# A change to a kernel

A Trainium2 kernel in Tile for eight cores. Each change is traced through the code before it is run; then its result is given, and at the end why.

## The inputs

From the reference program:

~~~python
kernel_name = 'mk_seq_postln_d1_jaxref_r4_9938ad'
~~~

The reference program's inputs, by name, type and shape, before any split over the cores:

~~~text
L0_attn_x: bfloat16 [8, 1024, 256]
L0_attn_w_qkv: bfloat16 [256, 768]
L0_attn_w_out: bfloat16 [256, 256]
L0_ffn_fc1_A: bfloat16 [64, 256, 64]
L0_ffn_fc1_B: bfloat16 [64, 64, 1024]
L0_ffn_fc2_A: bfloat16 [64, 1024, 64]
L0_ffn_fc2_B: bfloat16 [64, 64, 256]
L0_ffn_fc1_logits: bfloat16 [64]
L0_ffn_fc2_logits: bfloat16 [64]
~~~

## The kernel

This version passes the check below.

~~~python
import contextlib
import numpy as np
import ml_dtypes
import concourse.bass as bass
from concourse import mybir
from concourse.libnrt import PhysicalAddress, get_dma_mask_from_physical, logical_to_physical_core_id
F32 = mybir.dt.float32
BF = mybir.dt.bfloat16
U32 = mybir.dt.uint32
ALU = mybir.AluOpType
ACTF = mybir.ActivationFunctionType
AX = mybir.AxisListType
P = 128
NT = 8
D = 256
H = 16
HD = 16
FF = 1024
NR = 8
ALL = ("core_a", "core_b", "hbm")
def input_shard_spec():
    return {
        "L0_attn_x": (ALL, None, None),
        "L0_ffn_fc1_A": (None, "core_a", None),
        "L0_ffn_fc1_B": (None, None, ("core_b", "hbm")),
        "L0_ffn_fc2_A": (None, ALL, None),
    }
C_COS, C_SIN, C_ID, C_CAUSAL, C_BLK = 0, 128, 256, 384, 512
C_END = 512 + 136
K_IOTA, K_LT, K_RQ, K_I, K_ONE, K_NH = 0, 128, 192, 193, 194, 322
K_END = 323
def _tables():
    scale = float(HD ** (-0.25))
    half = HD // 2
    inv = (1.0 / np.float32(10000.0) ** (np.arange(half, dtype=np.float32) / np.float32(half))).astype(np.float32)
    fr = np.arange(NT * P, dtype=np.float32)[:, None] * inv[None, :]
    cos = np.cos(fr).astype(np.float32) * scale
    sin = np.sin(fr).astype(np.float32) * scale
    bt = np.zeros((P, C_END), np.float32)
    for t in range(NT):
        c, s = cos[t * P:(t + 1) * P], sin[t * P:(t + 1) * P]
        bt[:, C_COS + t * 16:C_COS + t * 16 + 16] = np.concatenate([c, c], 1)
        bt[:, C_SIN + t * 16:C_SIN + t * 16 + 16] = np.concatenate([-s, s], 1)
    bt[:, C_ID:C_ID + P] = np.eye(P)
    j, i = np.meshgrid(np.arange(P), np.arange(P), indexing="ij")
    bt[:, C_CAUSAL:C_CAUSAL + P] = (i >= j)
    for h in range(8):
        bt[h * 16:(h + 1) * 16, C_BLK + h * 17:C_BLK + (h + 1) * 17] = 1.0
    ft = np.zeros((P, K_END), np.float32)
    ft[:, K_IOTA:K_IOTA + P] = (np.arange(P) % 32)[None, :]
    ii = np.arange(P)
    ft[:, K_LT:K_LT + 64] = (np.arange(64)[None, :] < ii[:, None])
    ft[:, K_RQ] = ii // 32
    ft[:, K_I] = ii
    ft[:, K_ONE:K_ONE + P] = 1.0
    ft[:, K_NH] = -0.5
    return bt.astype(ml_dtypes.bfloat16), ft
def send(cc, arm, sem, every, cols, src):
    lg = arm.logical
    r = lg % NR
    phys = [logical_to_physical_core_id(lg - r + k, arm.node_id_4, trn_type="TRN2") for k in range(NR)]
    masks = [get_dma_mask_from_physical(p, phys[0]) for p in phys]
    dst = PhysicalAddress.from_phys(phys[0])
    cc.remote_dma(every[:, r, cols], src, remote_sem=sem, pid=dst.pnc, routing_id=dst.rid, dma_engine_mask=masks[r])
    if r == 0:
        cc.wait_inc(sem, sum(m.bit_count() for m in masks), acquire=[every[:, :, cols]])
def kernel(tc, ins, outs):
    nc = tc.nc
    x_d, wqkv_d, wout_d = ins["L0_attn_x"], ins["L0_attn_w_qkv"], ins["L0_attn_w_out"]
    a1_d, b1_d = ins["L0_ffn_fc1_A"], ins["L0_ffn_fc1_B"]
    a2_d, b2_d = ins["L0_ffn_fc2_A"], ins["L0_ffn_fc2_B"]
    lg = [ins["L0_ffn_fc1_logits"], ins["L0_ffn_fc2_logits"]]
    out = outs[0]
    bt_np, ft_np = _tables()
    bt_d = nc.inline_tensor(bt_np, name="ktab_bf")
    ft_d = nc.inline_tensor(ft_np, name="ktab_f32")
    ENG = mybir.EngineType
    CH = [list(range(NR))]
    with (
        tc.sbuf_pool(name="pers", bufs=1) as pp,
        tc.sbuf_pool(name="work", bufs=3) as wp,
        tc.psum_pool(name="ps", bufs=1) as ps,
        contextlib.ExitStack() as es,
    ):
        es.enter_context(tc.manual_schedule(engines={ENG.PE, ENG.Activation, ENG.DVE, ENG.Pool}))
        def S(shape, dt=F32, name="s_ps"):
            return ps.tile(shape, dt, name=name, tag="S", bufs=4)
        def Y(shape, dt=F32, name="y_ps"):
            return ps.tile(shape, dt, name=name, tag="Y", bufs=2)
        def O(shape, dt=F32, name="o_ps"):
            return ps.tile(shape, dt, name=name, tag="O", bufs=1)
        lrow = pp.tile([64, 2, 64], BF, name="lrow")
        lcolb = pp.tile([64, 2], BF, name="lcolb")
        ft = pp.tile([P, K_END], F32, name="ft")
        bt = pp.tile([P, C_END], BF, name="bt")
        x_sb = pp.tile([P, NT, D], BF, name="x_sb")
        wqkv = pp.tile([P, 2, 768], BF, name="wqkv")
        wout = pp.tile([P, 2, D], BF, name="wout")
        xv = x_d[0].rearrange("(t p) d -> p t d", p=P)
        nc.scalar.dma_start(out=bt[:], in_=bt_d[:, :])
        nc.sync.dma_start(out=x_sb[:, 0:2], in_=xv[:, 0:2])
        nc.scalar.dma_start(out=wqkv[:], in_=wqkv_d.rearrange("(a p) n -> p a n", p=P))
        for s in range(2):
            nc.sync.dma_start(out=lrow[:, s, :], in_=lg[s].rearrange("(o k) -> o k", o=1).to_broadcast([64, 64]))
            nc.sync.dma_start(out=lcolb[:, s:s + 1], in_=lg[s].rearrange("(k o) -> k o", o=1))
        nc.scalar.dma_start(out=ft[:], in_=ft_d[:, :])
        nc.sync.dma_start(out=x_sb[:, 2:8], in_=xv[:, 2:8])
        nc.sync.dma_start(out=wout[:], in_=wout_d.rearrange("(a p) n -> p a n", p=P))
        ident = bt[:, C_ID:C_ID + P]
        causal = bt[:, C_CAUSAL:C_CAUSAL + P]
        every = pp.tile([P, NR, NT * D], BF, name="every")
        vaug = pp.tile([P, NT, H, 17], BF, name="vaug")
        qx = [pp.tile([P, 2, D], BF, name=f"qx{i}") for i in range(3)]
        nc.gpsimd.memset(vaug[:, :, :, 16:17], 1.0)
        for q in qx:
            nc.gpsimd.memset(q[:], 0.0)
        nc.vector.memset(every[:, 0:3], 0.0)
        nc.gpsimd.memset(every[:, 3:6], 0.0)
        for r in (6, 7):
            nc.scalar.copy(out=every[:, r], in_=every[:, 0])
        xT = pp.tile([P, 2, NT, P], BF, name="xT")
        qT = pp.tile([P, 2, 2, NT, P], BF, name="qT")
        kT = pp.tile([P, 2, NT, P], BF, name="kT")
        ktok = pp.tile([P, NT, D], BF, name="ktok")
        def xtr(t0, n):
            for t in range(t0, t0 + n):
                xt_ps = Y([P, 2, P], BF, name="xt_ps")
                for a in range(2):
                    nc.tensor.transpose(xt_ps[:, a, :], x_sb[:, t, a * P:(a + 1) * P], ident)
                if t % 2 == 0:
                    nc.vector.tensor_copy(out=xT[:, :, t, :], in_=xt_ps[:])
                else:
                    nc.scalar.copy(out=xT[:, :, t, :], in_=xt_ps[:])
        lcol = pp.tile([64, 2], F32, name="lcol")
        nmax = pp.tile([64, 2], F32, name="nmax")
        gt = pp.tile([64, 2], F32, name="gt")
        eq = pp.tile([64, 2], F32, name="eq")
        rank = pp.tile([64, 2], F32, name="rank")
        ee = pp.tile([64, 2, 2], F32, name="ee")
        esel = pp.tile([64, 2], F32, name="esel")
        junk = pp.tile([64, 4, 64], F32, name="junk")
        perm = pp.tile([64, 2, P], F32, name="perm")
        widx = []
        def topk_a():
            nc.vector.tensor_copy(out=lcol[:], in_=lcolb[:])
            nc.vector.tensor_reduce(out=nmax[:], in_=lrow[:], axis=AX.X, op=ALU.max, negate=True)
            for s in range(2):
                nc.scalar.activation(out=ee[:, s, 1:2], in_=lcol[:, s:s + 1], func=ACTF.Exp, bias=nmax[:, s:s + 1])
                nc.vector.tensor_copy(out=ee[:, s, 0:1], in_=ft[0:64, K_I:K_I + 1])
                nc.vector.tensor_scalar(out=junk[:, s], in0=lrow[:, s, :], scalar1=lcol[:, s:s + 1], scalar2=None,
                                        op0=ALU.is_gt, op1=ALU.add, accum_out=gt[:, s:s + 1])
                nc.vector.scalar_tensor_tensor(out=junk[:, 2 + s], in0=lrow[:, s, :], scalar=lcol[:, s:s + 1],
                                               in1=ft[0:64, K_LT:K_LT + 64], op0=ALU.is_equal, op1=ALU.mult,
                                               accum_out=eq[:, s:s + 1])
            nc.vector.tensor_tensor(out=rank[:], in0=gt[:], in1=eq[:], op=ALU.add)
            for s in range(2):
                nc.vector.tensor_scalar(out=perm[:, s, :], in0=ft[0:64, K_IOTA:K_IOTA + P], scalar1=rank[:, s:s + 1],
                                        scalar2=None, op0=ALU.is_equal)
                nc.vector.scalar_tensor_tensor(out=esel[:, s:s + 1], in0=rank[:, s:s + 1], scalar=31.5,
                                               in1=ee[:, s, 1:2], op0=ALU.is_lt, op1=ALU.mult)
        def topk_b():
            pi = O([P, 2, 4], name="pi")
            for s in range(2):
                nc.tensor.matmul(pi[:, s, 0:2], lhsT=perm[:, s, :], rhs=ee[:, s, :], start=True, stop=True)
            for s in range(2):
                nc.tensor.matmul(pi[:, s, 2:3], lhsT=ft[0:64, K_ONE:K_ONE + P], rhs=esel[:, s:s + 1], start=True,
                                 stop=True)
            for s in range(2):
                idxa = pp.tile([32, 1], U32, name=f"idxa{s}")
                idxb = pp.tile([P, 1], U32, name=f"idxb{s}")
                rs = pp.tile([P, 1], F32, name=f"rs{s}")
                w = pp.tile([P, 1], F32, name=f"w{s}")
                nc.vector.tensor_copy(out=idxa[:], in_=pi[0:32, s, 0:1])
                nc.vector.tensor_scalar(out=idxb[:], in0=pi[:, s, 0:1], scalar1=4.0, scalar2=ft[:, K_RQ:K_RQ + 1],
                                        op0=ALU.mult, op1=ALU.add)
                nc.vector.reciprocal(out=rs[:], in_=pi[:, s, 2:3])
                nc.vector.tensor_tensor(out=w[:], in0=pi[:, s, 1:2], in1=rs[:], op=ALU.mult)
                widx.append((idxa, idxb, w))
        abig, bbig = [], []
        RUN = 8192 - 48
        def gathers():
            for s, (ad, bd) in enumerate(((a1_d, b1_d), (a2_d, b2_d))):
                idxa, idxb, w = widx[s]
                ab = pp.tile([P, 8192], BF, name=f"ab{s}")
                bb = pp.tile([P, 16, 256], BF, name=f"bb{s}")
                for rq in range(4):
                    nc.gpsimd.indirect_dma_start(
                        out=ab[32 * rq:32 * rq + 32, 0:RUN], out_offset=None,
                        in_=ad.rearrange("k d r -> k (d r)"),
                        in_offset=bass.IndirectOffsetOnAxis(ap=idxa[:, 0:1], axis=0),
                        element_offset=rq * 16)
                nc.gpsimd.indirect_dma_start(
                    out=bb[:].rearrange("p a b -> p (a b)"), out_offset=None,
                    in_=bd.rearrange("k (q r) f -> (k q) (r f)", q=4),
                    in_offset=bass.IndirectOffsetOnAxis(ap=idxb[:, 0:1], axis=0))
                abig.append(ab)
                bbig.append(bb)
        tmp = {}
        def qkv(t):
            qk_ps = S([P, 512], name="qk_ps")
            v_ps = Y([P, 256], name="v_ps")
            for a in range(2):
                nc.tensor.matmul(qk_ps[:], lhsT=xT[:, a, t, :], rhs=wqkv[:, a, 0:512], start=(a == 0), stop=(a == 1))
            for a in range(2):
                nc.tensor.matmul(v_ps[:], lhsT=xT[:, a, t, :], rhs=wqkv[:, a, 512:768], start=(a == 0), stop=(a == 1))
            tmp["qkv", t] = (qk_ps, v_ps)
        def evac(t):
            qk_ps, v_ps = tmp.pop(("qkv", t))
            qk = wp.tile([P, 512], BF, name="qk")
            nc.scalar.copy(out=qk[:], in_=qk_ps[:])
            nc.scalar.copy(out=vaug[:, t, :, 0:16], in_=v_ps[:].rearrange("p (h e) -> p h e", h=H))
            tmp["qk", t] = qk
        def rope(t, pool_add):
            qk = tmp.pop(("qk", t))
            ta = wp.tile([P, 512], BF, name="ta")
            tb = wp.tile([P, 512], BF, name="tb")
            cosv = bt[:, C_COS + t * 16:C_COS + t * 16 + 16].unsqueeze(1).to_broadcast([P, 32, 16])
            nc.vector.tensor_tensor(out=ta[:].rearrange("p (h e) -> p h e", e=16),
                                    in0=qk[:].rearrange("p (h e) -> p h e", e=16), in1=cosv, op=ALU.mult)
            qk4 = qk[:].rearrange("p (h u e) -> p h u e", u=2, e=8)
            tb4 = tb[:].rearrange("p (h u e) -> p h u e", u=2, e=8)
            for u in range(2):
                sv = bt[:, C_SIN + t * 16 + u * 8:C_SIN + t * 16 + u * 8 + 8].unsqueeze(1).to_broadcast([P, 32, 8])
                nc.vector.tensor_tensor(out=tb4[:, :, u, :], in0=qk4[:, :, 1 - u, :], in1=sv, op=ALU.mult)
            tt = wp.tile([P, 512], BF, name="tt")
            (nc.gpsimd if pool_add else nc.vector).tensor_tensor(out=tt[:], in0=ta[:], in1=tb[:], op=ALU.add)
            tmp["tt", t] = tt
        def expo(t):
            tt = tmp["tt", t]
            te = wp.tile([P, 512], BF, name="te")
            nc.scalar.activation(out=te[:], in_=tt[:], func=ACTF.Exp)
            tmp["te", t] = te
        def elu(t):
            tt, te = tmp.pop(("tt", t)), tmp.pop(("te", t))
            t1 = wp.tile([P, 512], BF, name="t1")
            nc.vector.tensor_scalar(out=t1[:], in0=tt[:], scalar1=1.0, scalar2=None, op0=ALU.add)
            tu = wp.tile([P, 512], BF, name="tu")
            nc.vector.tensor_scalar(out=tu[:], in0=te[:], scalar1=1.0, scalar2=None, op0=ALU.min)
            q = qx[t % 3]
            for o in range(2):
                def ev(ap):
                    return ap.rearrange("p (g o e) -> p g o e", o=2, e=16)[:, :, o, :]
                nc.vector.tensor_tensor(out=ev(q[:, o, :]), in0=ev(t1[:, 0:256]), in1=ev(tu[:, 0:256]), op=ALU.max)
            nc.vector.tensor_tensor(out=ktok[:, t, :], in0=t1[:, 256:512], in1=tu[:, 256:512], op=ALU.max)
        def qktr(t):
            q = qx[t % 3]
            tr = S([P, 6, P], BF, name="tr_ps")
            for a in range(2):
                for o in range(2):
                    nc.tensor.transpose(tr[:, a * 2 + o, :], q[:, o, a * P:(a + 1) * P], ident)
                nc.tensor.transpose(tr[:, 4 + a, :], ktok[:, t, a * P:(a + 1) * P], ident)
            tmp["tr", t] = tr
        def trevac(t):
            tr = tmp.pop(("tr", t))
            nc.vector.tensor_copy(out=qT[:, :, :, t, :].rearrange("p a o k -> p (a o) k"), in_=tr[:, 0:4, :])
            nc.scalar.copy(out=kT[:, :, t, :], in_=tr[:, 4:6, :])
        def ok(t):
            return 0 <= t < NT
        def a1_period(t):
            if ok(t + 1):
                qkv(t + 1)
            if ok(t):
                rope(t, t >= 4)
                expo(t)
            if ok(t - 1):
                elu(t - 1)
                qktr(t - 1)
            if ok(t - 2):
                trevac(t - 2)
            if ok(t + 1):
                evac(t + 1)
        x1 = pp.tile([P, NT, D], BF, name="x1")
        eps_nh = ft[:, K_NH:K_NH + 1]
        def ln_stats(key, src_ps):
            st6 = wp.tile([P, 6], F32, name="st6")
            mv = wp.tile([P, 2], F32, name="mv")
            nc.vector.bn_stats(out=st6[:], in_=src_ps)
            nc.vector.bn_aggr(out=mv[:], in_=st6[:])
            tmp[key] = mv
        def ln_rstd(key, neg):
            mv = tmp[key]
            ve = wp.tile([P, 1], F32, name="ve")
            rstd = wp.tile([P, 1], F32, name="rstd")
            nc.gpsimd.tensor_scalar(out=ve[:], in0=mv[:, 1:2], scalar1=1e-5, scalar2=None, op0=ALU.add)
            nc.gpsimd.tensor_tensor(out=rstd[:], in0=ve[:], in1=eps_nh, op=ALU.pow)
            nmr = None
            if neg:
                nmr = wp.tile([P, 1], F32, name="nmr")
                nc.vector.scalar_tensor_tensor(out=nmr[:], in0=mv[:, 0:1], scalar=-1.0, in1=rstd[:], op0=ALU.mult,
                                               op1=ALU.mult)
            tmp[key] = (mv, rstd, nmr)
        def scores(t):
            sc = [S([P, 2, 2, P], name="sc") for _ in range(4)]
            for a in range(2):
                for g in range(4):
                    r = slice(32 * g, 32 * g + 32)
                    nc.tensor.matmul(sc[g][:, a, :, :], lhsT=kT[r, a, t, :], rhs=qT[r, a, :, t, :],
                                     start=(a == 0), stop=(a == 1), skip_group_check=True)
            tmp["sc", t] = sc
        def masks(t):
            sc = tmp.pop(("sc", t))
            sT = wp.tile([P, 4, 2, 2, P], BF, name="sT")
            for g in (2, 0, 3, 1):
                if g < 2:
                    nc.vector.tensor_tensor(
                        out=sT[:, g].rearrange("p a o k -> p (a o) k"), in0=sc[g][:].rearrange("p a o k -> p (a o) k"),
                        in1=causal.unsqueeze(1).to_broadcast([P, 4, P]), op=ALU.mult)
                else:
                    sr = wp.tile([P, 4, P], BF, name="sr")
                    nc.scalar.copy(out=sr[:], in_=sc[g][:].rearrange("p a o k -> p (a o) k"))
                    nc.gpsimd.affine_select(out=sT[:, g].rearrange("p a o k -> p (a o) k"), in_=sr[:],
                                            pattern=[[0, 4], [1, P]], compare_op=ALU.is_ge, fill=0.0, base=0,
                                            channel_multiplier=-1)
            tmp["sT", t] = sT
        def state(t):
            if t == 0:
                tmp["st_ps"] = ps.tile([P, 2, 136], F32, name="st_ps", tag="ST", bufs=1)
            for a in range(2):
                nc.tensor.matmul(tmp["st_ps"][:, a, :], lhsT=ktok[:, t, a * P:(a + 1) * P],
                                 rhs=vaug[:, t, a * 8:(a + 1) * 8, :],
                                 start=(t == 0 and a == 0), stop=True, skip_group_check=True)
        def stmask(t):
            st = wp.tile([P, 2, 136], BF, name="st")
            nc.vector.tensor_tensor(out=st[:], in0=tmp["st_ps"][:],
                                    in1=bt[:, C_BLK:C_BLK + 136].unsqueeze(1).to_broadcast([P, 2, 136]), op=ALU.mult)
            tmp["st", t] = st
        def pv(t):
            o_ps = O([P, H, 17], name="o_ps")
            first = True
            if t > 0:
                st = tmp.pop(("st", t))
                for a in range(2):
                    for o in range(2):
                        nc.tensor.matmul(o_ps[:, a * 8:(a + 1) * 8, :], lhsT=qT[:, a, o, t, :], rhs=st[:, a, :],
                                         start=first, stop=False, skip_group_check=True)
                        first = False
            sT = tmp.pop(("sT", t))
            for g in (0, 2, 1, 3):
                for a in range(2):
                    for o in range(2):
                        h = a * 8 + 2 * g + o
                        last = (g == 3 and a == 1 and o == 1)
                        nc.tensor.matmul(o_ps[:, h, :], lhsT=sT[:, g, a, o, :], rhs=vaug[:, t, h, :],
                                         start=first, stop=last, skip_group_check=True)
                        first = False
            tmp["o", t] = o_ps
        def onorm(t):
            o_ps = tmp.pop(("o", t))
            den = wp.tile([P, H], F32, name="den")
            rec = wp.tile([P, H], F32, name="rec")
            nc.vector.tensor_scalar(out=den[:], in0=o_ps[:, :, 16], scalar1=1e-6, scalar2=None, op0=ALU.max)
            nc.vector.reciprocal(out=rec[:], in_=den[:])
            ob = wp.tile([P, D], BF, name="ob")
            nc.vector.tensor_tensor(out=ob[:].rearrange("p (h e) -> p h e", e=16), in0=o_ps[:, :, 0:16],
                                    in1=rec[:].unsqueeze(2).to_broadcast([P, H, 16]), op=ALU.mult)
            tmp["ob", t] = ob
        def otr(t):
            ob = tmp.pop(("ob", t))
            y = Y([P, 512], name="oy_ps")
            for a in range(2):
                nc.tensor.matmul(y[:, 256 + a * P:256 + (a + 1) * P], lhsT=ob[:, a * P:(a + 1) * P], rhs=ident,
                                 start=True, stop=True, skip_group_check=True)
            oT = wp.tile([P, 256], BF, name="oT")
            nc.scalar.copy(out=oT[:], in_=y[:, 256:512])
            tmp["y", t] = (y, oT)
        def wo(t):
            y, oT = tmp["y", t]
            for a in range(2):
                nc.tensor.matmul(y[:, 0:256], lhsT=oT[:, a * P:(a + 1) * P], rhs=wout[:, a, :], start=(a == 0), stop=False,
                                 skip_group_check=True)
            for a in range(2):
                nc.tensor.matmul(y[:, a * P:(a + 1) * P], lhsT=xT[:, a, t, :], rhs=ident, start=False,
                                 stop=(a == 1), skip_group_check=True)
        def x1norm(t):
            mv, rstd, nmr = tmp.pop(("mva", t))
            y, _ = tmp.pop(("y", t))
            nc.scalar.activation(out=x1[:, t, :], in_=y[:, 0:256], func=ACTF.Identity, bias=nmr[:], scale=rstd[:])
        def a2_period(t):
            if ok(t):
                state(t)
                masks(t)
            if ok(t - 1):
                onorm(t - 1)
            if ok(t + 1):
                scores(t + 1)
                if t >= 0:
                    stmask(t + 1)
            if ok(t - 2):
                ln_stats(("mva", t - 2), tmp["y", t - 2][0][:, 0:256])
                ln_rstd(("mva", t - 2), True)
            if ok(t):
                pv(t)
            if ok(t - 1):
                otr(t - 1)
                wo(t - 1)
            if ok(t - 2):
                x1norm(t - 2)
        wmine = pp.tile([P, 512], BF, name="wmine")
        wall = pp.tile([P, NR, 512], BF, name="wall")
        def bscale(s):
            bbs = pp.tile([P, 16, 256], BF, name=f"bbs{s}")
            nc.vector.tensor_scalar(out=bbs[:], in0=bbig[s][:], scalar1=widx[s][2][:], scalar2=None, op0=ALU.mult)
            tmp["bbs", s] = bbs
        def compose(s):
            bbs = tmp.pop(("bbs", s))
            w_ps = Y([P, 256], name="w_ps")
            av = abig[s][:].rearrange("p (d r) -> p d r", r=64)
            for r in range(16):
                nc.tensor.matmul(w_ps[:], lhsT=av[:, :, r], rhs=bbs[:, r, :], start=(r == 0), stop=(r == 15))
            nc.scalar.copy(out=wmine[:, s * 256:(s + 1) * 256], in_=w_ps[:])
        def wgather():
            with tc.collective(replica_groups=CH, shared_outs=[wall[:]], sems=1) as cc:
                (recv,) = cc.sems
                inc = cc.remote_dma_broadcast_einops(wall[:], wmine[:], remote_sem=recv, repeat="R p f -> S p R f")
                cc.wait_inc(recv, inc, acquire=[wall[:]])
        mine = pp.tile([P, NT, D], BF, name="mine")
        def x1tr(t):
            x1t_ps = O([P, 2, P], BF, name="x1t_ps")
            for a in range(2):
                nc.tensor.transpose(x1t_ps[:, a, :], x1[:, t, a * P:(a + 1) * P], ident)
            x1T = wp.tile([P, 2, P], BF, name="x1T")
            nc.vector.tensor_copy(out=x1T[:], in_=x1t_ps[:])
            tmp["x1T", t] = x1T
        def ffn1(t):
            x1T = tmp["x1T", t]
            hT = wp.tile([P, 8, P], BF, name="hT")
            for hf in range(2):
                h_ps = S([P, 4, P], name="h_ps")
                for j in range(4):
                    ft_i = hf * 4 + j
                    for a in range(2):
                        c0 = (ft_i % 2) * P
                        nc.tensor.matmul(h_ps[:, j, :], lhsT=wall[:, a * 4 + ft_i // 2, c0:c0 + P], rhs=x1T[:, a, :],
                                         start=(j == 0 and a == 0), stop=(a == 1), skip_group_check=True)
                nc.scalar.activation(out=hT[:, hf * 4:(hf + 1) * 4, :], in_=h_ps[:], func=ACTF.Gelu_apprx_tanh)
            tmp["hT", t] = hT
        def ffn2(t):
            x1T, hT = tmp.pop(("x1T", t)), tmp.pop(("hT", t))
            y_ps = Y([P, D], name="y2_ps")
            for f in range(8):
                nc.tensor.matmul(y_ps[:], lhsT=hT[:, f, :], rhs=wall[:, f, 256:512], start=(f == 0), stop=False,
                                 skip_group_check=True)
            for a in range(2):
                nc.tensor.matmul(y_ps[:, a * P:(a + 1) * P], lhsT=x1T[:, a, :], rhs=ident, start=False, stop=(a == 1),
                                 skip_group_check=True)
            tmp["y2", t] = y_ps
        def fnorm(t):
            y_ps = tmp.pop(("y2", t))
            ln_stats(("mvf", t), y_ps[:])
            ln_rstd(("mvf", t), False)
            mv, rstd, _ = tmp.pop(("mvf", t))
            nc.vector.tensor_scalar(out=mine[:, t, :], in0=y_ps[:], scalar1=mv[:, 0:1], scalar2=rstd[:],
                                    op0=ALU.subtract, op1=ALU.mult)
        PIECES = [(0, 2), (2, 2), (4, 2), (6, 1), (7, 1)]
        def send_piece(cc, i):
            t0, n = PIECES[i]
            cols = slice(t0 * D, (t0 + n) * D)
            for arm in tc.SwitchCoreId([ENG.Pool], n=256):
                send(cc, arm, cc.sems[i], every, cols, mine[:, t0:t0 + n, :].rearrange("p t d -> p (t d)"))
            for t in range(t0, t0 + n):
                nc.sync.dma_start(out=out[:, t * P:(t + 1) * P, :].rearrange("r p d -> p r d"),
                                  in_=every[:, :, t * D:(t + 1) * D])
        xtr(0, 2)
        qkv(0)
        topk_a()
        evac(0)
        xtr(2, 2)
        topk_b()
        xtr(4, 4)
        gathers()
        for t in range(0, NT + 2):
            a1_period(t)
            if t == NT - 1:
                pass
        cc2 = None
        for t in range(-1, NT + 2):
            a2_period(t)
            if t == 1:
                bscale(0)
                compose(0)
            if t == 2:
                bscale(1)
                compose(1)
            if t == 3:
                wgather()
            if t == 6:
                cc2 = es.enter_context(tc.collective(replica_groups=CH, shared_outs=[every[:]], sems=len(PIECES)))
        nxt = 0
        for t in range(-2, NT + 2):
            if ok(t + 2):
                x1tr(t + 2)
            if ok(t + 1):
                ffn1(t + 1)
            if ok(t):
                ffn2(t)
            if ok(t - 1):
                fnorm(t - 1)
            if nxt < len(PIECES) and sum(PIECES[nxt]) <= t - 1:
                send_piece(cc2, nxt)
                nxt += 1
        while nxt < len(PIECES):
            send_piece(cc2, nxt)
            nxt += 1
~~~

## The check

Each version is built for the chip and then run in the instruction-level simulator with its race detector on. The run must end, and the outputs must be finite and agree with the reference within bounds. A version can fail by a data race, a semaphore race, a deadlock, NaN or inf, wrong values, a read of memory that it has not written, or a refusal by the build. The simulator fills memory that was never written with NaN and refuses most reads of bytes that still belong to an earlier tile. Tile gives a tile its slot at its first write; tiles of one tag take their slots in the order in which the code first writes them, while other ready work may be reordered; a deadlock over slots is found when the kernel is built.

## Change 1, to the kernel above

~~~diff
--- before.py
+++ after.py
@@ -55,15 +55,23 @@
     ft[:, K_ONE:K_ONE + P] = 1.0
     ft[:, K_NH] = -0.5
     return bt.astype(ml_dtypes.bfloat16), ft
-def send(cc, arm, sem, every, cols, src):
+def send(nc, cc, arm, sem, every, mine, out, t0, n):
     lg = arm.logical
     r = lg % NR
     phys = [logical_to_physical_core_id(lg - r + k, arm.node_id_4, trn_type="TRN2") for k in range(NR)]
     masks = [get_dma_mask_from_physical(p, phys[0]) for p in phys]
     dst = PhysicalAddress.from_phys(phys[0])
-    cc.remote_dma(every[:, r, cols], src, remote_sem=sem, pid=dst.pnc, routing_id=dst.rid, dma_engine_mask=masks[r])
-    if r == 0:
-        cc.wait_inc(sem, sum(m.bit_count() for m in masks), acquire=[every[:, :, cols]])
+    cols = slice(t0 * D, (t0 + n) * D)
+    if r:
+        cc.remote_dma(every[:, r - 1, cols], mine[:, t0:t0 + n, :].rearrange("p t d -> p (t d)"), remote_sem=sem,
+                      pid=dst.pnc, routing_id=dst.rid, dma_engine_mask=masks[r])
+    else:
+        cc.wait_inc(sem, sum(m.bit_count() for m in masks[1:]), acquire=[every[:, :, cols]])
+        for t in range(t0, t0 + n):
+            nc.sync.dma_start(out=out[0, t * P:(t + 1) * P, :], in_=mine[:, t, :])
+        for t in range(t0, t0 + n):
+            nc.sync.dma_start(out=out[1:NR, t * P:(t + 1) * P, :].rearrange("r p d -> p r d"),
+                              in_=every[:, :, t * D:(t + 1) * D])
 def kernel(tc, ins, outs):
     nc = tc.nc
     x_d, wqkv_d, wout_d = ins["L0_attn_x"], ins["L0_attn_w_qkv"], ins["L0_attn_w_out"]
@@ -90,47 +98,37 @@
         def O(shape, dt=F32, name="o_ps"):
             return ps.tile(shape, dt, name=name, tag="O", bufs=1)
         lrow = pp.tile([64, 2, 64], BF, name="lrow")
-        lcolb = pp.tile([64, 2], BF, name="lcolb")
         ft = pp.tile([P, K_END], F32, name="ft")
         bt = pp.tile([P, C_END], BF, name="bt")
         x_sb = pp.tile([P, NT, D], BF, name="x_sb")
         wqkv = pp.tile([P, 2, 768], BF, name="wqkv")
         wout = pp.tile([P, 2, D], BF, name="wout")
         xv = x_d[0].rearrange("(t p) d -> p t d", p=P)
+        for s, eng in enumerate((nc.sync, nc.scalar)):
+            eng.dma_start(out=lrow[:, s, :], in_=lg[s].rearrange("(o k) -> o k", o=1).to_broadcast([64, 64]))
         nc.scalar.dma_start(out=bt[:], in_=bt_d[:, :])
         nc.sync.dma_start(out=x_sb[:, 0:2], in_=xv[:, 0:2])
         nc.scalar.dma_start(out=wqkv[:], in_=wqkv_d.rearrange("(a p) n -> p a n", p=P))
-        for s in range(2):
-            nc.sync.dma_start(out=lrow[:, s, :], in_=lg[s].rearrange("(o k) -> o k", o=1).to_broadcast([64, 64]))
-            nc.sync.dma_start(out=lcolb[:, s:s + 1], in_=lg[s].rearrange("(k o) -> k o", o=1))
-        nc.scalar.dma_start(out=ft[:], in_=ft_d[:, :])
+        nc.gpsimd.dma_start(out=ft[:], in_=ft_d[:, :])
         nc.sync.dma_start(out=x_sb[:, 2:8], in_=xv[:, 2:8])
         nc.sync.dma_start(out=wout[:], in_=wout_d.rearrange("(a p) n -> p a n", p=P))
         ident = bt[:, C_ID:C_ID + P]
         causal = bt[:, C_CAUSAL:C_CAUSAL + P]
-        every = pp.tile([P, NR, NT * D], BF, name="every")
+        every = pp.tile([P, NR - 1, NT * D], BF, name="every")
         vaug = pp.tile([P, NT, H, 17], BF, name="vaug")
         qx = [pp.tile([P, 2, D], BF, name=f"qx{i}") for i in range(3)]
         nc.gpsimd.memset(vaug[:, :, :, 16:17], 1.0)
         for q in qx:
             nc.gpsimd.memset(q[:], 0.0)
-        nc.vector.memset(every[:, 0:3], 0.0)
-        nc.gpsimd.memset(every[:, 3:6], 0.0)
-        for r in (6, 7):
-            nc.scalar.copy(out=every[:, r], in_=every[:, 0])
         xT = pp.tile([P, 2, NT, P], BF, name="xT")
         qT = pp.tile([P, 2, 2, NT, P], BF, name="qT")
         kT = pp.tile([P, 2, NT, P], BF, name="kT")
         ktok = pp.tile([P, NT, D], BF, name="ktok")
-        def xtr(t0, n):
-            for t in range(t0, t0 + n):
-                xt_ps = Y([P, 2, P], BF, name="xt_ps")
-                for a in range(2):
-                    nc.tensor.transpose(xt_ps[:, a, :], x_sb[:, t, a * P:(a + 1) * P], ident)
-                if t % 2 == 0:
-                    nc.vector.tensor_copy(out=xT[:, :, t, :], in_=xt_ps[:])
-                else:
-                    nc.scalar.copy(out=xT[:, :, t, :], in_=xt_ps[:])
+        def xtr(t, tag, eng):
+            xt_ps = tag([P, 2, P], BF, name="xt_ps")
+            for a in range(2):
+                nc.tensor.transpose(xt_ps[:, a, :], x_sb[:, t, a * P:(a + 1) * P], ident)
+            eng(out=xT[:, :, t, :], in_=xt_ps[:])
         lcol = pp.tile([64, 2], F32, name="lcol")
         nmax = pp.tile([64, 2], F32, name="nmax")
         gt = pp.tile([64, 2], F32, name="gt")
@@ -138,16 +136,18 @@
         rank = pp.tile([64, 2], F32, name="rank")
         ee = pp.tile([64, 2, 2], F32, name="ee")
         esel = pp.tile([64, 2], F32, name="esel")
-        junk = pp.tile([64, 4, 64], F32, name="junk")
+        junk = pp.tile([64, 6, 64], F32, name="junk")
         perm = pp.tile([64, 2, P], F32, name="perm")
         widx = []
         def topk_a():
-            nc.vector.tensor_copy(out=lcol[:], in_=lcolb[:])
+            for s in range(2):
+                nc.vector.scalar_tensor_tensor(out=junk[:, s], in0=lrow[:, s, :], scalar=1.0, in1=ident[0:64, 0:64],
+                                               op0=ALU.mult, op1=ALU.mult, accum_out=lcol[:, s:s + 1])
             nc.vector.tensor_reduce(out=nmax[:], in_=lrow[:], axis=AX.X, op=ALU.max, negate=True)
             for s in range(2):
                 nc.scalar.activation(out=ee[:, s, 1:2], in_=lcol[:, s:s + 1], func=ACTF.Exp, bias=nmax[:, s:s + 1])
                 nc.vector.tensor_copy(out=ee[:, s, 0:1], in_=ft[0:64, K_I:K_I + 1])
-                nc.vector.tensor_scalar(out=junk[:, s], in0=lrow[:, s, :], scalar1=lcol[:, s:s + 1], scalar2=None,
+                nc.vector.tensor_scalar(out=junk[:, 4 + s], in0=lrow[:, s, :], scalar1=lcol[:, s:s + 1], scalar2=None,
                                         op0=ALU.is_gt, op1=ALU.add, accum_out=gt[:, s:s + 1])
                 nc.vector.scalar_tensor_tensor(out=junk[:, 2 + s], in0=lrow[:, s, :], scalar=lcol[:, s:s + 1],
                                                in1=ft[0:64, K_LT:K_LT + 64], op0=ALU.is_equal, op1=ALU.mult,
@@ -257,8 +257,12 @@
         def ok(t):
             return 0 <= t < NT
         def a1_period(t):
+            if ok(t + 4):
+                xtr(t + 4, O, nc.scalar.copy)
+            if ok(t + 2):
+                qkv(t + 2)
             if ok(t + 1):
-                qkv(t + 1)
+                evac(t + 1)
             if ok(t):
                 rope(t, t >= 4)
                 expo(t)
@@ -267,8 +271,6 @@
                 qktr(t - 1)
             if ok(t - 2):
                 trevac(t - 2)
-            if ok(t + 1):
-                evac(t + 1)
         x1 = pp.tile([P, NT, D], BF, name="x1")
         eps_nh = ft[:, K_NH:K_NH + 1]
         def ln_stats(key, src_ps):
@@ -286,7 +288,7 @@
             nmr = None
             if neg:
                 nmr = wp.tile([P, 1], F32, name="nmr")
-                nc.vector.scalar_tensor_tensor(out=nmr[:], in0=mv[:, 0:1], scalar=-1.0, in1=rstd[:], op0=ALU.mult,
+                nc.gpsimd.scalar_tensor_tensor(out=nmr[:], in0=mv[:, 0:1], scalar=-1.0, in1=rstd[:], op0=ALU.mult,
                                                op1=ALU.mult)
             tmp[key] = (mv, rstd, nmr)
         def scores(t):
@@ -297,20 +299,20 @@
                     nc.tensor.matmul(sc[g][:, a, :, :], lhsT=kT[r, a, t, :], rhs=qT[r, a, :, t, :],
                                      start=(a == 0), stop=(a == 1), skip_group_check=True)
             tmp["sc", t] = sc
-        def masks(t):
-            sc = tmp.pop(("sc", t))
+        def masks_dve(t, g):
+            sc, sT = tmp["sc", t], tmp["sT", t]
+            nc.vector.tensor_tensor(
+                out=sT[:, g].rearrange("p a o k -> p (a o) k"), in0=sc[g][:].rearrange("p a o k -> p (a o) k"),
+                in1=causal.unsqueeze(1).to_broadcast([P, 4, P]), op=ALU.mult)
+        def masks_pool(t):
+            sc = tmp["sc", t]
             sT = wp.tile([P, 4, 2, 2, P], BF, name="sT")
-            for g in (2, 0, 3, 1):
-                if g < 2:
-                    nc.vector.tensor_tensor(
-                        out=sT[:, g].rearrange("p a o k -> p (a o) k"), in0=sc[g][:].rearrange("p a o k -> p (a o) k"),
-                        in1=causal.unsqueeze(1).to_broadcast([P, 4, P]), op=ALU.mult)
-                else:
-                    sr = wp.tile([P, 4, P], BF, name="sr")
-                    nc.scalar.copy(out=sr[:], in_=sc[g][:].rearrange("p a o k -> p (a o) k"))
-                    nc.gpsimd.affine_select(out=sT[:, g].rearrange("p a o k -> p (a o) k"), in_=sr[:],
-                                            pattern=[[0, 4], [1, P]], compare_op=ALU.is_ge, fill=0.0, base=0,
-                                            channel_multiplier=-1)
+            for g in (2, 3):
+                sr = wp.tile([P, 4, P], BF, name="sr")
+                nc.scalar.copy(out=sr[:], in_=sc[g][:].rearrange("p a o k -> p (a o) k"))
+                nc.gpsimd.affine_select(out=sT[:, g].rearrange("p a o k -> p (a o) k"), in_=sr[:],
+                                        pattern=[[0, 4], [1, P]], compare_op=ALU.is_ge, fill=0.0, base=0,
+                                        channel_multiplier=-1)
             tmp["sT", t] = sT
         def state(t):
             if t == 0:
@@ -324,16 +326,19 @@
             nc.vector.tensor_tensor(out=st[:], in0=tmp["st_ps"][:],
                                     in1=bt[:, C_BLK:C_BLK + 136].unsqueeze(1).to_broadcast([P, 2, 136]), op=ALU.mult)
             tmp["st", t] = st
+        def inter(t):
+            o_ps = O([P, H, 17], name="o_ps")
+            tmp["o", t] = o_ps
+            if t == 0:
+                return
+            st = tmp.pop(("st", t))
+            for a in range(2):
+                for o in range(2):
+                    nc.tensor.matmul(o_ps[:, a * 8:(a + 1) * 8, :], lhsT=qT[:, a, o, t, :], rhs=st[:, a, :],
+                                     start=(a == 0 and o == 0), stop=False, skip_group_check=True)
         def pv(t):
-            o_ps = O([P, H, 17], name="o_ps")
-            first = True
-            if t > 0:
-                st = tmp.pop(("st", t))
-                for a in range(2):
-                    for o in range(2):
-                        nc.tensor.matmul(o_ps[:, a * 8:(a + 1) * 8, :], lhsT=qT[:, a, o, t, :], rhs=st[:, a, :],
-                                         start=first, stop=False, skip_group_check=True)
-                        first = False
+            o_ps = tmp["o", t]
+            first = t == 0
             sT = tmp.pop(("sT", t))
             for g in (0, 2, 1, 3):
                 for a in range(2):
@@ -343,17 +348,28 @@
                         nc.tensor.matmul(o_ps[:, h, :], lhsT=sT[:, g, a, o, :], rhs=vaug[:, t, h, :],
                                          start=first, stop=last, skip_group_check=True)
                         first = False
-            tmp["o", t] = o_ps
-        def onorm(t):
+        def den(t):
+            dn = wp.tile([P, H], F32, name="dn")
+            nc.vector.tensor_scalar(out=dn[:], in0=tmp["o", t][:, :, 16], scalar1=1e-6, scalar2=None, op0=ALU.max)
+            tmp["dn", t] = dn
+        def rec(t):
+            rc = wp.tile([P, H], F32, name="rc")
+            nc.vector.reciprocal(out=rc[:], in_=tmp.pop(("dn", t))[:])
+            tmp["rc", t] = rc
+        def obm(t):
             o_ps = tmp.pop(("o", t))
-            den = wp.tile([P, H], F32, name="den")
-            rec = wp.tile([P, H], F32, name="rec")
-            nc.vector.tensor_scalar(out=den[:], in0=o_ps[:, :, 16], scalar1=1e-6, scalar2=None, op0=ALU.max)
-            nc.vector.reciprocal(out=rec[:], in_=den[:])
             ob = wp.tile([P, D], BF, name="ob")
             nc.vector.tensor_tensor(out=ob[:].rearrange("p (h e) -> p h e", e=16), in0=o_ps[:, :, 0:16],
-                                    in1=rec[:].unsqueeze(2).to_broadcast([P, H, 16]), op=ALU.mult)
+                                    in1=tmp.pop(("rc", t))[:].unsqueeze(2).to_broadcast([P, H, 16]), op=ALU.mult)
             tmp["ob", t] = ob
+        def bnst(key, src_ps):
+            st6 = wp.tile([P, 6], F32, name="st6")
+            nc.vector.bn_stats(out=st6[:], in_=src_ps)
+            tmp[key] = st6
+        def bnag(key):
+            mv = wp.tile([P, 2], F32, name="mv")
+            nc.vector.bn_aggr(out=mv[:], in_=tmp[key][:])
+            tmp[key] = mv
         def otr(t):
             ob = tmp.pop(("ob", t))
             y = Y([P, 512], name="oy_ps")
@@ -378,20 +394,32 @@
         def a2_period(t):
             if ok(t):
                 state(t)
-                masks(t)
             if ok(t - 1):
-                onorm(t - 1)
+                den(t - 1)
+            if ok(t):
+                masks_pool(t)
+                masks_dve(t, 0)
+            if ok(t - 1):
+                rec(t - 1)
+            if ok(t - 2):
+                bnst(("mva", t - 2), tmp["y", t - 2][0][:, 0:256])
+            if ok(t - 1):
+                obm(t - 1)
+                otr(t - 1)
+            if ok(t - 2):
+                bnag(("mva", t - 2))
+                ln_rstd(("mva", t - 2), True)
+            if ok(t):
+                masks_dve(t, 1)
+            if ok(t + 1):
+                if t >= 0:
+                    stmask(t + 1)
+            if ok(t):
+                inter(t)
+                pv(t)
             if ok(t + 1):
                 scores(t + 1)
-                if t >= 0:
-                    stmask(t + 1)
-            if ok(t - 2):
-                ln_stats(("mva", t - 2), tmp["y", t - 2][0][:, 0:256])
-                ln_rstd(("mva", t - 2), True)
-            if ok(t):
-                pv(t)
             if ok(t - 1):
-                otr(t - 1)
                 wo(t - 1)
             if ok(t - 2):
                 x1norm(t - 2)
@@ -403,7 +431,7 @@
             tmp["bbs", s] = bbs
         def compose(s):
             bbs = tmp.pop(("bbs", s))
-            w_ps = Y([P, 256], name="w_ps")
+            w_ps = O([P, 256], name="w_ps") if s else ps.tile([P, 256], F32, name="w_ps", tag="ST", bufs=1)
             av = abig[s][:].rearrange("p (d r) -> p d r", r=64)
             for r in range(16):
                 nc.tensor.matmul(w_ps[:], lhsT=av[:, :, r], rhs=bbs[:, r, :], start=(r == 0), stop=(r == 15))
@@ -446,7 +474,8 @@
             tmp["y2", t] = y_ps
         def fnorm(t):
             y_ps = tmp.pop(("y2", t))
-            ln_stats(("mvf", t), y_ps[:])
+            bnst(("mvf", t), y_ps[:])
+            bnag(("mvf", t))
             ln_rstd(("mvf", t), False)
             mv, rstd, _ = tmp.pop(("mvf", t))
             nc.vector.tensor_scalar(out=mine[:, t, :], in0=y_ps[:], scalar1=mv[:, 0:1], scalar2=rstd[:],
@@ -454,34 +483,29 @@
         PIECES = [(0, 2), (2, 2), (4, 2), (6, 1), (7, 1)]
         def send_piece(cc, i):
             t0, n = PIECES[i]
-            cols = slice(t0 * D, (t0 + n) * D)
-            for arm in tc.SwitchCoreId([ENG.Pool], n=256):
-                send(cc, arm, cc.sems[i], every, cols, mine[:, t0:t0 + n, :].rearrange("p t d -> p (t d)"))
-            for t in range(t0, t0 + n):
-                nc.sync.dma_start(out=out[:, t * P:(t + 1) * P, :].rearrange("r p d -> p r d"),
-                                  in_=every[:, :, t * D:(t + 1) * D])
-        xtr(0, 2)
+            for arm in tc.SwitchCoreId([ENG.Pool, ENG.SP], n=256):
+                send(nc, cc, arm, cc.sems[i], every, mine, out, t0, n)
+        xtr(0, Y, nc.vector.tensor_copy)
+        xtr(1, Y, nc.vector.tensor_copy)
         qkv(0)
         topk_a()
         evac(0)
-        xtr(2, 2)
         topk_b()
-        xtr(4, 4)
+        qkv(1)
+        xtr(2, O, nc.scalar.copy)
+        xtr(3, O, nc.vector.tensor_copy)
         gathers()
         for t in range(0, NT + 2):
             a1_period(t)
-            if t == NT - 1:
-                pass
+            if t == 6:
+                bscale(0)
+                compose(0)
+        bscale(1)
+        compose(1)
         cc2 = None
         for t in range(-1, NT + 2):
             a2_period(t)
             if t == 1:
-                bscale(0)
-                compose(0)
-            if t == 2:
-                bscale(1)
-                compose(1)
-            if t == 3:
                 wgather()
             if t == 6:
                 cc2 = es.enter_context(tc.collective(replica_groups=CH, shared_outs=[every[:]], sems=len(PIECES)))
~~~

### Trace

1. The diff, in order.
 - `send`: seven senders write `every[:, r - 1, cols]`; core 0 waits for `masks[1:]` and issues the output DMAs itself.
 - Loads: `lcolb` goes, `lrow` leads both queues, `ft` moves to gpsimd.
 - `every` shrinks to 7 slots and loses its memsets.
 - `xtr` handles one tile with a chosen tag and engine.
 - `topk_a`: `lcol` comes from a diagonal product; `junk` has 6 rows.
 - `a1_period`: `xtr(t+4)` on O, `qkv(t+2)`, earlier `evac`.
 - `nmr` moves to gpsimd.
 - `masks`, `pv`, `onorm` and `ln_stats` are split; `a2_period` is reordered.
 - `compose` uses ST and O, and runs earlier; `wgather` moves to t == 1.
 - `send_piece` switches over Pool and SP.

2. `lcol`. `in0=lrow[:, s, :]` is [64,64], with every logit in each row; `in1=ident[0:64, 0:64]` keeps element k on partition k. The accumulated sum is that logit plus zeros, so the fp32 value equals the bf16 logit and `is_equal` still finds it. `accum_out` with `op1=mult` sums here just as the `eq` line requires. Junk rows 0-1, 2-3 and 4-5 do not overlap. `ident` comes from `bt`, whose load precedes this use. No bytes are missing.

3. Prologue tags. Y: xt0, xt1, v0 (after the copy of xt0), v1 (after xt1). O has one bank: pi, xt2, xt3. PE issues the pi matmuls, then `qkv(1)`, then xt2; the DVE readers of pi wait on no later PE work. xt3 waits for ScalarE's copy of xt2, which stands behind the exponentials and `evac(0)`, both fed by earlier instructions. No cycle appears.

4. First loop, S with four slots. Writes run qk0, qk1, qk2 (t=0), qk3, tr0 (t=1), qk4, tr1 (t=2), qk5, tr2 (t=3). tr0 takes qk0's slot, freed by `evac(0)`. qk4 takes qk1's, freed at t=0. tr1 takes qk2's, freed by `evac(2)` at t=1. qk5 takes qk3's, freed at t=2. tr2 takes tr0's, freed by `trevac(0)` at t=2. Later periods repeat this; at t=6, t=7 and t=8 only tr5, tr6 and tr7 are written. For Y, v(t+2) needs `evac(t)`, traced one period earlier. `qkv(2)` reads xT tile 2, written in the prologue; `qkv(t+2)` for t=2 reads tile 4, written at t=0. The last `xtr` is tile 7 at t=3 and its reader is at t=5.

5. Does `qk` overrun its three buffers now that `evac(t+1)` precedes `rope(t)`? Live tiles are qk(t) and qk(t+1); the third earlier tile was read by `rope(t-2)`. Two live, three slots.

6. Composition. `w_ps` for s=0 is 256 fp32, `st_ps` is 272 fp32; each fits one 2 KiB bank under ST. `compose(0)` at t=6 is first written before `state(0)`, and the copy to `wmine` frees it. Could stale has_written bits corrupt the state? As the Trainium skill's PSUM page states, a first matmul's start clears the bits of the whole bank over its quadrants, and `state(0)` starts at a=0; a=1 then overwrites columns 136-271. s=1 uses O between xt7 and o_ps(0). The gathers were issued before either, and need only DVE results of `topk_b`.

7. Second loop, a middle period t=3. PE: state(3), otr(2), inter(3), pv(3), scores(4), wo(2). DVE: den(2), mask g0, rec(2), bnst(1), obm(2), bnag(1), mask g1, stmask(4). ScalarE: two `sr` copies, the `oT` copy, x1norm(1). Pool: two selects, then ve, rstd, nmr. otr(2) needs obm(2), which needs pv(2) from period 2. inter(3) writes O after den(2) and obm(2), its last readers, and reads st(3) from period 2. pv(3) needs masks whose inputs are scores(3), already issued. scores(4) needs only those masks finished. Y holds y(1) and y(2); y(0) was freed by x1norm(0). Nothing waits on a later instruction of its own queue.

8. Edges. At t=-1 only scores(0) is issued. At t=0, `inter(0)` makes `o_ps` without writing and `pv(0)` sets `first = t == 0`, so the bank is started. For t=7 `stmask` is skipped; at t=9 x1norm(7) finishes. `tmp["sc", t]` is never popped: does that hold a bank? Releases depend on the tile's accessors, and all of those are traced, so the dictionary entry is no accessor.

9. `nmr` on Pool reads `mv` and `rstd`, both SBUF [128,1], so PSUM is not touched. The Trainium skill does not say whether this operation exists there; the printed lines show SBUF fp32 arithmetic only. `rstd` is produced on the same partitions, with the dependency tracked.

10. `wgather` at t==1 reads `wmine`, both halves copied by ScalarE before the loop. Pool may stall for its peers, but each peer's send depends on nothing later.

11. Who writes `every` before it is read? Cores r=1..7 fill slots 0..6 on core 0. Core 0's `wait_inc` counts seven masks, matching exactly seven sends, with `acquire=[every[:, :, cols]]`; the SP reads follow inside the same arm and only there. Other cores no longer read their own `every`, so the removed zero fill loses no reader. `wall` likewise has no local write and is acquired through `shared_outs`. Slot r-1 goes to `out[1:NR]` row r; `out[0]` takes `mine`. Shapes [128,7,256] agree on both sides. Each piece has its own semaphore, so no counts mix.

12. Do cores 1-7 lose their output? Formerly they wrote zeros, which could not equal a reference, so those outputs were not compared as results. Whether finiteness is asked of them is left out.

13. Weighing: no certain fault was met. The riskiest access is the read of unfilled `every`, closed by `wait_inc(sem, sum(m.bit_count() for m in masks[1:]), ...)` in core 0's arm. Remaining doubt lies in the SP work inside the switch and the Pool operand form. The forecast is a pass.

Verdict before the run: it passes the check (chance of passing: 77 in 100).

### Result

The version was refused by the build.

~~~text
ValueError: I-711: Engine Pool is invalid for TensorScalarPtr instruction. Must be DVE. A scalar_tensor_tensor runs only on the Vector engine (DVE), and the compiler refuses the program. Use nc.vector.scalar_tensor_tensor
~~~

## Trying a fix

The message names engine Pool and the instruction TensorScalarPtr, which it identifies as `scalar_tensor_tensor`, a form allowed only on DVE. I-711 is the refused instruction's own name. Change 1 rewrote `nc.vector.scalar_tensor_tensor(out=nmr[:], ...` in `ln_rstd` as `nc.gpsimd.scalar_tensor_tensor`; the other printed uses, in `topk_a`, are on `nc.vector`. The repair must supply mean times -1 times `rstd` without that form. Going back to `nc.vector` would do, but would give up the move of `nmr` to Pool and put DVE behind Pool's `rstd` before `masks_dve(t, 1)`. Two Pool instructions keep the move: `tensor_scalar` with the immediate -1.0, then `tensor_tensor` with `rstd`. Both forms already stand on Pool for `ve` and `rstd`. No other printed gpsimd line has the slip.

~~~diff
--- before.py
+++ after.py
@@ -289,6 +289,7 @@
             if neg:
                 nmr = wp.tile([P, 1], F32, name="nmr")
-                nc.gpsimd.scalar_tensor_tensor(out=nmr[:], in0=mv[:, 0:1], scalar=-1.0, in1=rstd[:], op0=ALU.mult,
-                                               op1=ALU.mult)
+                nm = wp.tile([P, 1], F32, name="nm")
+                nc.gpsimd.tensor_scalar(out=nm[:], in0=mv[:, 0:1], scalar1=-1.0, scalar2=None, op0=ALU.mult)
+                nc.gpsimd.tensor_tensor(out=nmr[:], in0=nm[:], in1=rstd[:], op=ALU.mult)
             tmp[key] = (mv, rstd, nmr)
         def scores(t):
~~~

No `scalar_tensor_tensor` remains on Pool, and the product is the same, since multiplying by -1 is exact. The new tile `nm` has one fp32 per partition in three buffers, and `every` gave up a whole slot, so space is no concern. Both instructions follow `rstd` on Pool and add no wait on later work. The remaining risk is a fault hidden behind the refusal, chiefly the SP output work inside the core switch. Chance of passing: 82 in 100.

The patched version was refused by the build.

~~~text
ValueError: After the barrier signal I-1051 (kernel.py:512), a core can reach the end of the program without waiting for the barrier (by arm 4 of any switch_core_id). On that path, issue one of the tc.collective's transfers or signals, or call its wait_entry_barrier.
~~~

### A second try, on top of the first

The engine refusal is gone, and another fault that it hid now shows. After the barrier signal I-1051, traced at kernel.py:512, one path ends without the barrier wait; the message places it in arm 4 of any core switch. The collective is likely `cc2`, since `wgather` sends on every core. Formerly `send` called `cc.remote_dma` in every arm. Change 1 put it under `if r:`, so the arm with r = 0 has only `cc.wait_inc`, a declaration that is no transfer or signal, and local DMAs to `out`. None of its five pieces supplies the wait. How arm 4 maps to r = 0 is not shown. The repair must put the wait on every path. One `wait_entry_barrier` ahead of the first switch covers all arms; its required `synchronizes` likely takes the shared buffer, `every`.

~~~diff
--- before.py
+++ after.py
@@ -485,4 +485,6 @@
         def send_piece(cc, i):
             t0, n = PIECES[i]
+            if i == 0:
+                cc.wait_entry_barrier(synchronizes=[every[:]])
             for arm in tc.SwitchCoreId([ENG.Pool, ENG.SP], n=256):
                 send(nc, cc, arm, cc.sems[i], every, mine, out, t0, n)
~~~

Piece 0 always comes first, so one unconditional call precedes every arm, the one without a transfer included. Each core signals on entering `cc2` before that wait, and no signal depends on a later send, so no cycle among the cores is expected. The counts of the sends stay as they are. The risks are the guessed value of `synchronizes`, how later transfers treat a barrier already awaited, and a further fault in the Pool and SP switch. Chance of passing: 70 in 100.

The patched version passed the check.

The runs bear out both faults: the two Pool instructions ended the first refusal, and the wait on `cc2` ended the second, which confirms the likely collective. The patched version passed, though it was not run on a chip. The patch cures both and keeps every part of the change. Why `synchronizes` should name `every` remains a guess; the run shows only that the list is accepted. By the message, a wait only on the path without a transfer, in the `else:` branch of `send` for piece 0, should also do.

## Why change 1 failed

The operation takes two tensors, `mv[:, 0:1]` and `rstd[:]`, and a scalar, and is allowed on the Vector engine alone. That rule comes from the build's message. Operand shapes, memory and ordering play no part. In the passing kernel the product ran on `nc.vector`.

The second rule comes from the second message: once a core has signalled a collective's entry barrier, each path to its end must wait for it, by a transfer or signal of that collective or by an explicit wait. In the passing kernel core 0's own send did so.

On a chip. The build refuses this version, so no program exists and nothing reaches a chip.

The trace in hindsight. Step 9 looked at the faulty line and missed the fault. It says "the printed lines show SBUF fp32 arithmetic only", which settles nothing: fp32 operands in SBUF do not make an instruction legal on Pool. Step 13 kept the form as a doubt and still forecast a pass. The printed code gave a hint, not proof: every other `scalar_tensor_tensor` is on `nc.vector`, while Pool's small work in `ln_rstd` uses `tensor_scalar` and `tensor_tensor`.

Step 11 counted the seven sends rightly but did not ask what core 0 loses with the eighth: its last transfer in `cc2`. Step 13 named the read of `every` as the riskiest access and said that `wait_inc` closes it. That holds for the count; the declaration does not wait for the entry barrier.

Step 11 also says that `wall` "is acquired through `shared_outs`", a slip that does not bear on the result. What makes this core's later reads of `wall` wait is `acquire=[wall[:]]` in `cc.wait_inc(recv, inc, acquire=[wall[:]])`. The failing version was never run. The patched version, with the same slots, tags and counts for the sends, passed.

To carry over. When a change moves an instruction from `nc.vector` to `nc.gpsimd`, check that this instruction itself is allowed on Pool, apart from its memory and shapes; `scalar_tensor_tensor` is allowed on the Vector engine only. When a change takes a core's last transfer or signal out of a collective, check that the core still waits for the entry barrier; `cc.wait_inc` does not do it.
